# A change to a kernel

A Trainium2 kernel in raw Bass. Each change is traced through the code before it is run; then its result is given, and at the end why.

## The inputs

From the reference program:

~~~python
kernel_name = 'mk_gnn_preln_d2_gnn_r32_8db48f'
~~~

The reference program's inputs, by name, type and shape:

~~~text
x: float32 [625, 512]
src: int32 [10000]
dst: int32 [10000]
edge_type_3: int32 [10000]
node_type_3: int32 [625]
L0_gnn_W_rel: float32 [3, 512, 512]
L0_gnn_b_rel: float32 [3, 512]
L0_gnn_W_self: float32 [3, 512, 512]
L0_gnn_b_self: float32 [3, 512]
L1_gnn_W_qkv: float32 [1536, 512]
L1_gnn_b_qkv: float32 [1536]
L1_gnn_W_ff: float32 [512, 512]
L1_gnn_b_ff: float32 [512]
~~~

## The kernel

This version passes the check below. Parts that the changes do not touch are left out, as marked.

~~~python
from contextlib import ExitStack
import concourse.bass as bass
from concourse import mybir
F32 = mybir.dt.float32
F32R = mybir.dt.float32r
F16 = mybir.dt.float16
F8 = mybir.dt.float8e4
U32 = mybir.dt.uint32
I32 = mybir.dt.int32
ALU = mybir.AluOpType
ACT = mybir.ActivationFunctionType
AX = mybir.AxisListType
P = 128
BIG = 1.0e30
EPS = 1e-5
EXACT16 = 2048
def gnn_kernel(nc, x_d, src_d, dst_d, etype_d, ntype_d, wrel_d, brel_d, wself_d, bself_d,
               wqkv_d, bqkv_d, wff_d, bff_d, out_d):
    N, D = x_d.shape
    E = src_d.shape[0]
    R = wrel_d.shape[0]
    T = wself_d.shape[0]
    DK = 64
    H = D // DK
    KD = D // P
    NT = -(-N // P)
    NP = NT * P
    LAST = N - (NT - 1) * P
    EVEN = LAST // 16 * 16
    EL = 125
    EC = E // EL
# ... lines 32 to 38 stand in the diff
    SORTED = NT + T - 1
    SP = SORTED * P
    KEYS = NT * R * WIN
    SCALE = float(DK) ** -0.5
    BG = 32
    BROWS = 2 * BG + R + T
    NS, NPR = 3, 6
    assert (N, D, E, R, T) == (625, 512, 10000, 3, 3) and EC * EL == E
    with ExitStack() as ctx:
        def sb(name, shape, dt):
            return ctx.enter_context(nc.sbuf_tensor(name, shape, dt))
        def sem(name):
            return ctx.enter_context(nc.semaphore(name))
        xs = sb("xs", [P, NT, D], F32)
        ident = sb("ident", [P, P], F32)
        ident_r = sb("ident_r", [P, P], F32R)
        ident16 = sb("ident16", [P, P], F16)
        bhl = sb("bhl", [BROWS, D], F32R)
        bv_rows = sb("bv_rows", [P, D], F32)
        bff_rows = sb("bff_rows", [P, D], F32)
# ... lines 59 to 66 left out
        cnt6 = sb("cnt6", [BROWS, NP], F32R)
        bqkv_r = sb("bqkv_r", [3 * KD, P], F32)
        bqk = sb("bqk", [P, 2 * KD], F32)
# ... lines 70 to 77 left out
        place_u = sb("place_u", [P, NT], U32)
        stats = sb("stats", [P, NT, 6], F32)
        mv = sb("mv", [P, 2, NT, 2], F32)
# ... lines 81 to 89 left out
        Z_BYTES = 2 * KD * NP * 4
        W_BYTES = 2 * KD * D * 4
        RAW_BYTES = KD * D * 4
        ctx.enter_context(nc.sbuf_tensor("arena", [P, 167936 // 4], F32))
        arena0 = nc.sbuf_base - 167936
        def place(name, offset, shape, dt):
            return nc.alloc_sbuf_tensor_at(name, shape, dt, offset=arena0 + offset)
        o_z1, o_z0 = 0, Z_BYTES
        o_w = 2 * Z_BYTES
# ... lines 99 to 107 stand in the diff
        raw = [place(f"raw{i}", o_raw + i * RAW_BYTES, [P, KD, D], F32) for i in range(2)]
        h16 = place("h16", o_r4, [P, 2, NT, D], F16)
        adjT = place("adjT", o_r4 + 10240, [P, NT, R, NP], F16)
        adjT_res = place("adjT_res", o_r4 + 29440, [P, NT, R, NP], F8)
# ... lines 112 to 116 left out
        picked = place("picked", o_r4 + 55808, [P, 2, NW * G], F32)
        picked_row = place("picked_row", o_r4 + 61504, [P, NW * G], F16)
# ... lines 119 to 125 stand in the diff
        bounds = place("bounds", o_r4 + 64000, [1, 3, 32], I32)
        bounds_f = place("bounds_f", o_r4 + 64384, [1, 4, 32], F32)
        tile_iota = place("tile_iota", o_r4 + 61280, [P, 8], F32)
        full = place("full", o_r4 + 61312, [P, NT], F32)
# ... lines 130 to 137 stand in the diff
        wffT = place("wffT", o_r4 + 49152, [P, 2, KD, D], F32R)
        q_st = place("q_st", o_z0, [P, H, NP], F32R)
# ... lines 140 to 149 left out
        sorted_d = nc.dram_tensor("sorted_rows", [SP, D], F32, kind="Internal").ap()
        self_d = nc.dram_tensor("self_rows", [SP, D], F32, kind="Internal").ap()
        norm_hl = place("norm_hl", o_r4 + 35328, [P, 2, H, DK], F32R)
        banks = ctx.enter_context(nc.psum_tensor("banks", [P, 8, 512], F32))
        s_fill = sem("s_fill")
# ... lines 155 to 157 left out
        s_x = sem("s_x")
        s_bias = sem("s_bias")
# ... lines 160 to 162 left out
        s_raw = [sem("s_raw0"), sem("s_raw1")]
        s_keys = sem("s_keys")
# ... lines 165 to 174 left out
        s_whole = sem("s_whole")
        s_adj = sem("s_adj")
        s_type = sem("s_type")
        s_place = sem("s_place")
# ... lines 179 to 187 stand in the diff
        s_factor = sem("s_factor")
        s_std = sem("s_std")
        s_y0 = sem("s_y0")
        s_y = sem("s_y")
        s_h16hi = sem("s_h16hi")
        s_whi = sem("s_whi")
        s_wlo = sem("s_wlo")
# ... lines 195 to 201 stand in the diff
        s_h16lo = sem("s_h16lo")
        s_mask = sem("s_mask")
# ... lines 204 to 222 left out
        s_xb = sem("s_xb")
        s_fin = sem("s_fin")
# ... lines 225 to 233 stand in the diff
            schedule += [("gemm", 1, it)] + wt_units[3 * it:3 * it + 3]
        schedule += [("wt", 3, 0), ("wt", 3, 1)]
        for it in range(NT):
# ... lines 237 to 240 left out
            if it == 0:
                schedule += [("wt", 3, 2), ("wt", 3, 3)]
# ... lines 243 to 260 stand in the diff
        def m_cols(part):
            return (0, 4 * P) if part == 0 else (4 * P, P)
# ... lines 263 to 271 left out
        for it in range(NT):
# ... lines 273 to 297 left out
        def _(sp):
# ... lines 299 to 301 left out
            sp.dma_start(xs[:, 0:NT - 1, :], x_d[0:(NT - 1) * P, :].rearrange("(t p) d -> p t d", p=P)
                         ).then_inc(s_x, 16)
            sp.dma_start(xs[0:EVEN, NT - 1, :], x_d[(NT - 1) * P:(NT - 1) * P + EVEN, :]).then_inc(s_x, 16)
            sp.dma_start(xs[EVEN:LAST, NT - 1, :], x_d[(NT - 1) * P + EVEN:N, :]).then_inc(s_x, 16)
            sp.wait_ge(s_x, 48)
# ... lines 307 to 327 stand in the diff
                elif q < R + 3:
                    w = wqkv_d[(q - R) * D:(q - R + 1) * D, :].rearrange("(k p) n -> p k n", p=P)
# ... lines 330 to 341 left out
        def _(pool):
# ... lines 343 to 356 left out
            nc.gpsimd.memset(picked[:], 0.0).then_inc(s_fill, 1)
            nc.gpsimd.iota(iota[:], [[1, KEYS]], base=1, channel_multiplier=0,
                           allow_small_or_imprecise_dtypes=True).then_inc(s_fill, 1)
            nc.gpsimd.memset(edge_keys[:], 0.0).then_inc(s_fill, 1)
# ... lines 361 to 367 stand in the diff
                           allow_small_or_imprecise_dtypes=True).then_inc(s_fill, 1)
            nc.gpsimd.iota(full[:], [[P, NT]], base=0, channel_multiplier=0,
                           allow_small_or_imprecise_dtypes=True).then_inc(s_fill, 1)
            pool.wait_ge(s_fill, 17)
# ... lines 372 to 374 left out
            nc.gpsimd.memset(sel6[:], 0.0).then_inc(s_fill, 1)
            nc.gpsimd.memset(mask6[:], 0.0).then_inc(s_fill, 1)
            nc.gpsimd.memset(eps_c[:], EPS).then_inc(s_fill, 1)
            pool.wait_ge(s_fill, 20)
# ... lines 379 to 385 stand in the diff
            pool.wait_ge(s_zero, 16)
            for it in range(NT):
                pool.wait_ge(s_y0, it + 1)
                nc.gpsimd.indirect_dma_start(sorted_d, bass.IndirectOffsetOnAxis(ap=place_u[:, it:it + 1], axis=0),
                                             in0[:, it, :], None).then_inc(s_scat, 16)
            for it in range(NT):
# ... lines 392 to 406 stand in the diff
                pool.wait_ge(s_ln, n + 1)
# ... lines 408 to 415 stand in the diff
                nc.gpsimd.tensor_tensor(xs[:, it, :], xs[:, it, :], bff_rows[:], ALU.add).then_inc(s_xb, 1)
            pool.wait_ge(s_xb, NT)
# ... lines 418 to 431 left out
        def _(act):
            act.dma_start(edges_i[:, 2, :], etype_d.rearrange("(c p) -> c p", p=EL)).then_inc(s_edges, 16)
            act.wait_ge(s_fill, 1)
            act.dma_start(ntype_i[0:NT - 1, :], ntype_d[0:(NT - 1) * P].rearrange("(t p) -> t p", p=P)
# ... lines 436 to 453 stand in the diff
                                     bias=eps_c[:]).then_inc(s_std, 1)
            def store_window(w):
                act.wait_ge(s_slot, G * (w + 1))
                nc.scalar.activation(adjT[:, :, :, w * WIN:(w + 1) * WIN],
                                     banks[:, w % 2, 0:NT * R * WIN].rearrange("p (t r i) -> p t r i", t=NT, r=R),
                                     ACT.Copy).then_inc(s_adj, 1)
            act.wait_ge(s_fill, FILLS)
# ... lines 461 to 480 stand in the diff
                    return
                act.wait_ge(s_unit, number[u] + 1)
                if kind == "h2T":
                    it = u[1]
                    ins = nc.scalar.activation(h2T[:, 0, :, it * P:(it + 1) * P],
# ... lines 486 to 496 stand in the diff
                    if u == ("wt", 0, 0):
                        act.wait_ge(s_mask, len(m_units))
                    to = wqkvT[:, 0, kt, g * D:(g + 1) * D] if g < 3 else wffT[:, 0, kt, :]
                    ins = nc.scalar.activation(to, bank(u), ACT.Copy)
                else:
                    _, a, half = u
# ... lines 503 to 512 left out
            def pipe_copy(u):
                kind, t = u
                act.wait_ge(s_pipe, pipe_no[u] + 1)
                if kind == "turn":
                    to = hsT[:, t % 4]
# ... lines 518 to 541 stand in the diff
                    if n_ln >= 2:
# ... lines 543 to 545 left out
                    n_ln += 1
# ... lines 547 to 554 stand in the diff
                                         scale=rstd[:, 1, it, 1:2]).then_inc(s_y, 1)
# ... lines 556 to 606 left out
        def _(dve):
            links = [0]
            def chain(ins):
                links[0] += 1
                ins.then_inc(s_chain, 1)
                dve.wait_ge(s_chain, links[0])
# ... lines 613 to 652 left out
            def window_bounds():
                dve.wait_ge(s_prep, 4)
                brow = banks[0:1, 3, 0:2 * NW]
                chain(nc.vector.tensor_copy(bounds_f[:, 0:2, 0:NW], brow.rearrange("p (b w) -> p b w", b=2)))
                chain(nc.vector.scalar_tensor_tensor(out=bounds_f[:, 2, 0:NW], in0=bounds_f[:, 0, 0:NW], scalar=1.0,
                                                     in1=bounds_f[:, 1, 0:NW], op0=ALU.add, op1=ALU.max))
                chain(nc.vector.tensor_tensor(bounds_f[:, 3, 0:NW], bounds_f[:, 2, 0:NW], bounds_f[:, 0, 0:NW],
                                              ALU.subtract))
                chain(nc.vector.tensor_reduce(bounds_f[:, 3, NW:NW + 1], bounds_f[:, 3, 0:NW], AX.X, ALU.max))
                nc.vector.tensor_copy(bounds[:, 2, 0:NW + 1], bounds_f[:, 3, 0:NW + 1]).then_inc(s_keys, 1)
                nc.vector.tensor_copy(bounds[:, 0, 0:NW], bounds_f[:, 0, 0:NW]).then_inc(s_keys, 1)
                nc.vector.tensor_copy(bounds[:, 1, 0:NW], bounds_f[:, 2, 0:NW]).then_inc(s_keys, 1)
            def chunk_keys():
                nc.vector.tensor_copy(edge_keys[0:EL, :, 0:EC], banks[0:EL, 2, 192:192 + 2 * EC]
                                      .rearrange("p (k c) -> p k c", k=2)).then_inc(s_keys, 1)
# ... lines 668 to 670 left out
            def type_masks():
                dve.wait_ge(s_prep, 5)
                for t in range(T):
                    nc.vector.tensor_scalar(type_mask[:, :, t], banks[:, 4, 400:400 + NT], float(t), None,
                                            ALU.is_equal).then_inc(s_type, 1)
# ... lines 676 to 688 left out
            def tile_types():
                chain(nc.vector.tensor_scalar(tile_off[:, 0, :], tile_iota[0:1, :], type_base[0:1, 1:2], None,
                                              ALU.is_ge))
                chain(nc.vector.scalar_tensor_tensor(out=tile_off[:, 1, :], in0=tile_iota[0:1, :],
                                                     scalar=type_base[0:1, 2:3], in1=tile_off[:, 0, :],
                                                     op0=ALU.is_ge, op1=ALU.add))
                nc.vector.tensor_scalar(tile_off_i[:], tile_off[:, 1, :], float(KD * D), None, ALU.mult
                                        ).then_inc(s_place, 1)
            def masks():
                dve.wait_ge(s_fill, FILLS)
                dve.wait_ge(s_type, 1 + T)
                for g in range(3):
                    nc.vector.tensor_copy(mask6[:, :, g * BG + R:g * BG + R + T], type_mask[:]
# ... lines 702 to 709 stand in the diff
                nc.vector.scalar_tensor_tensor(out=shift[:, layer, t0:t1], in0=mv[:, layer, t0:t1, 0], scalar=-1.0,
                                               in1=rstd[:, layer, t0:t1, 1], op0=ALU.mult, op1=ALU.mult
                                               ).then_inc(s_factor, 1)
# ... lines 713 to 717 left out
            def hot_group(w):
                par = w % 2
                if w >= 2:
                    dve.wait_ge(s_slot, G * (w - 1))
                nc.vector.tensor_tensor(row_hot[:, par], iota[:, 0:P].unsqueeze(1).broadcast_to([P, G, P]),
                                        picked_row[:, w * G:(w + 1) * G].unsqueeze(2).broadcast_to([P, G, P]),
                                        ALU.is_equal)
                for k in range(G):
                    n = w * G + k
                    key_one_hot(key_hot[:, par, k, :], picked[:, 1, n:n + 1], w).then_inc(s_hot, 1)
# ... lines 728 to 748 left out
            def unit_part(u):
# ... lines 750 to 760 left out
                elif kind == "cnt":
                    half = u[1]
                    cols = slice(half * HALF, (half + 1) * HALF)
                    lo_rows = slice(2 * BG, BROWS)
                    chain(nc.vector.tensor_copy(cnt6[:, cols], b[0:BROWS, 0:HALF]))
                    nc.vector.tensor_tensor(cnt6[lo_rows, cols], b[lo_rows, 0:HALF],
                                            cnt6[lo_rows, cols].bitcast(F32), ALU.subtract).then_inc(s_ufree, 1)
# ... lines 768 to 775 stand in the diff
                    to = (lambda part: wqkvT[:, part, kt, g * D:(g + 1) * D]) if g < 3 else \
                         (lambda part: wffT[:, part, kt, :])
                    nc.vector.tensor_tensor(to(1), b, to(0).bitcast(F32), ALU.subtract).then_inc(s_ufree, 1)
                elif kind == "m":
                    _, it, part = u
                    n = m_units.index(u)
                    c0, cn = m_cols(part)
# ... lines 783 to 824 left out
            dve.wait_ge(s_keys, PICKED)
# ... lines 826 to 858 stand in the diff
                    dve.wait_ge(s_bhi, 1)
# ... lines 860 to 865 stand in the diff
                    dve.wait_ge(s_self, 16 * NT)
# ... lines 867 to 869 left out
                    chain(nc.vector.scalar_tensor_tensor(out=xs[:, it, :], in0=self_sum[:, it, :], scalar=0.0,
                                                         in1=xs[:, it, :], op0=ALU.max, op1=ALU.add))
# ... lines 872 to 880 stand in the diff
                if kind == "smax":
# ... lines 882 to 931 left out
        def _(pe):
# ... lines 933 to 961 left out
            def first_chunks(w):
                if w >= 2:
                    pe.wait_ge(s_adj, w - 1)
                for k in range(G):
# ... lines 966 to 972 stand in the diff
               stop=True, skip_group_check=True)
# ... lines 974 to 978 left out
            def all_chunks():
                with pe.If(widest > G):
                    pe.wait_ge(s_adj, NW)
                    for w in range(NW):
# ... lines 983 to 985 left out
                        mm(banks[:, w % 2, 500:501], ident16[:], ident16[:, 0:1], start=True, stop=True,
                           skip_group_check=True)
                        with pe.Fori(0, count, F):
                            pe.wait_ge(s_further, pe.snap(filled, min_val=1, max_val=1 << 20))
                            pe.reg_add(filled, filled, F)
                            for k in range(F):
                                mm(banks[:, w % 2, 0:KEYS], further_row[:, k, :], further_key[:, k, :],
                                   start=False, stop=True, skip_group_check=True).then_inc(s_taken, 1)
                        mm(banks[:, w % 2, 500:501], ident16[:], ident16[:, 0:1], start=False, stop=True,
                           skip_group_check=True).then_inc(s_again, 1)
# ... lines 996 to 1018 stand in the diff
                kind = u[0]
# ... lines 1020 to 1027 left out
                elif kind == "cnt":
                    half = u[1]
                    cols = slice(half * HALF, (half + 1) * HALF)
# ... lines 1031 to 1035 left out
                    for it in range(NT):
                        a, z = max(it * P, half * HALF), min((it + 1) * P, (half + 1) * HALF)
                        if a < z:
                            mm(b[0:BROWS, a - half * HALF:z - half * HALF], mask6[:, it, :],
                               ident16[:, a - it * P:z - it * P], start=(a == half * HALF), stop=False,
                               skip_group_check=True)
# ... lines 1042 to 1046 left out
                    for r in range(R):
                        for jt in range(NT):
                            ins = mm(b[0:BROWS, 0:HALF], sel6[:, r, :], adjT[:, jt, r, cols], start=False,
                                     stop=(r == R - 1 and jt == NT - 1), skip_group_check=True)
# ... lines 1051 to 1057 stand in the diff
                    def add(adj, pick, start, stop):
                        for n, (p, jt) in enumerate(pick):
                            ins = mm(b[:, 0:HALF], h16[:, p, jt, feats], adj[:, jt, r, cols],
                                     start=(start and n == 0), stop=(stop and n == len(pick) - 1),
                                     skip_group_check=True)
                        return ins
# ... lines 1064 to 1071 left out
                    def add(adj, pick, start, stop):
                        for n, (r, jt) in enumerate(pick):
                            rows = (jt - tiles[0]) * P
                            ins = mm(b[:, rows:rows + P], adj[:, jt, r, it * P:(it + 1) * P], ident16[:],
                                     start=(start and n == 0), stop=(stop and n == len(pick) - 1),
                                     skip_group_check=True)
                        return ins
# ... lines 1079 to 1106 left out
            def gemm(to, lhs, it, weights, c0, cn, start=True):
                n = 0
                for kt in range(KD):
                    for pl, pw in PASSES:
                        ins = mm(to, lhs[:, pl, kt, it * P:(it + 1) * P], weights[:, pw, kt, c0:c0 + cn],
# ... lines 1112 to 1154 stand in the diff
                    it, h = divmod(n, H)
                    if n < H and n % 2 == 0:
# ... lines 1157 to 1243 left out
~~~

## The check

Each version is built for the chip and then run in the instruction-level simulator with its race detector on. The run must end, and the outputs must be finite and agree with the reference within bounds. A version can fail by a data race, a semaphore race, a deadlock, NaN or inf, wrong values, a read of memory that it has not written, or a refusal by the build. The simulator fills memory that was never written with NaN and refuses most reads of bytes that still belong to an earlier tile.

## Change 1, to the kernel above

~~~diff
--- before.py
+++ after.py
@@ -32,7 +32,6 @@
     WIN = 32
     NW = NP // WIN
     G, F = 6, 1
-    PIPE_FROM, PIPE_OVER = 8, 11
     HALF = NP // 2
     NK = N + N % 2
     KEY_COLS = (HALF, NK - HALF)
@@ -99,9 +98,13 @@
         o_raw = o_w + 2 * W_BYTES
         o_r4 = o_raw + 2 * RAW_BYTES + 2048
         o_ss = o_r4 + 4 * 4 * D * 2 * 4
-        hs = place("hs", o_z1, [P, SORTED, D], F32)
+        HS = 5
+        hs = place("hs", o_z1, [P, HS, D], F32)
+        y0 = [place("y0_hi", o_ss, [P, NT, D], F32R), place("y0_lo", o_z1 + 10240, [P, NT, D], F32R)]
         w_self = place("w_self", o_w, [P, T * KD * D], F32)
         hsT = place("hsT", o_w + T * KD * D * 4, [P, 4, KD, P], F32)
+        hT = [place("hT_hi", o_w + 16384, [P, KD, NP], F32R), place("hT_lo", o_z0 + 10240, [P, KD, NP], F32R)]
+        w0 = [place("w0_hi", o_raw + RAW_BYTES, [P, KD, D], F32R), place("w0_lo", o_raw, [P, KD, D], F32R)]
         zT = [place("zT_even", o_z0, [P, 2, KD, NP], F32R), place("zT_odd", o_z1, [P, 2, KD, NP], F32R)]
         h2T = place("h2T", o_z1, [P, 2, KD, NP], F32R)
         w_hl = [place(f"w_hl{i}", o_w + i * W_BYTES, [P, 2, KD, D], F32R) for i in range(2)]
@@ -119,7 +122,7 @@
         pick = place("pick", o_r4 + 56768, [EC, NW, G], F32)
         pick_iota = place("pick_iota", o_r4 + 57248, [EC, NW, G], F32)
         tiles_i = place("tiles_i", o_r4 + 57728, [EC, 2, EL], I32)
-        mcount = place("mcount", o_r4 + 39040, [P, 2, 512], F32)
+        mcount = place("mcount", o_r4 + 54400, [P, 2, 512], F32)
         edges_f = place("edges_f", o_r4 + 58752, [EC, 3, EL], F32)
         below = place("below", o_r4 + 60256, [P, P], F32)
         ones = place("ones", o_r4 + 60768, [P, P], F32)
@@ -130,8 +133,10 @@
         above = place("above", o_r4 + 61344, [P, T, NT], F32)
         place_f = place("place_f", o_r4 + 61408, [P, NT, T], F32)
         place_n = place("place_n", o_r4 + 61472, [P, NT], F32)
-        zero_rows = place("zero_rows", o_ss, [P, D], F32)
-        mlog = place("mlog", o_r4 + 43136, [P, 2, 512], F32)
+        zero_fill = adjT_res[:].rearrange("p t r i -> p (t r i)").bitcast(F32)
+        adj32 = place("adj32", o_r4 + 39040, [P, NT, NP], F32R)
+        res32 = place("res32", o_r4 + 51840, [P, NT, P], F32R)
+        mlog = place("mlog", o_r4 + 58496, [P, 2, 512], F32)
         self_sum = place("self_sum", o_ss, [P, NT, D], F32)
         in0 = place("in0", o_z0, [P, NT, D], F32)
         wqkvT = place("wqkvT", o_r4, [P, 2, KD, 3 * D], F32R)
@@ -179,9 +184,15 @@
         s_wself = [sem(f"s_wself{t}") for t in range(T)]
         s_zero = sem("s_zero")
         s_scat = sem("s_scat")
-        s_hs = [sem("s_hs0"), sem("s_hs1")]
+        s_hs = [sem(f"s_hs{i}") for i in range(5)]
         s_pipe = sem("s_pipe")
         s_pcopy = sem("s_pcopy")
+        s_plow = sem("s_plow")
+        s_w0hi = sem("s_w0hi")
+        s_w0lo = sem("s_w0lo")
+        s_conv = sem("s_conv")
+        s_res = sem("s_res")
+        s_agg = sem("s_agg")
         s_kept = sem("s_kept")
         s_self = sem("s_self")
         s_var = sem("s_var")
@@ -195,7 +206,6 @@
         s_unit = sem("s_unit")
         s_uhi = sem("s_uhi")
         s_ufree = sem("s_ufree")
-        s_gemm = sem("s_gemm")
         s_acc = sem("s_acc")
         s_mc = sem("s_mc")
         s_ln = sem("s_ln")
@@ -225,9 +235,9 @@
         s_out = [sem("s_out0"), sem("s_out1")]
         def z_units(r):
             return [("z", r, dt, half) for dt in range(KD) for half in range(2)]
-        schedule = [("cnt", 0, 0), ("cnt", 1, 0)] + z_units(0) + z_units(1)
+        schedule = [("cnt", 0, 0), ("cnt", 1, 0)] + z_units(1)
         for it in range(NT):
-            schedule += [("gemm", 0, it), ("m", it, 0), ("m", it, 1)]
+            schedule += [("agg", 0, it), ("m", it, 0), ("m", it, 1)]
         schedule += z_units(2)
         wt_units = [("wt", g, kt) for g in range(3) for kt in range(KD)]
         for it in range(NT):
@@ -243,18 +253,20 @@
         schedule += [("v", 0, 0), ("v", 1, 0), ("h2T", 3, 0), ("v", 2, 0), ("h2T", 4, 0), ("v", 3, 0), ("v", 4, 0)]
         schedule += [("k", a, half) for a in range(KD) for half in range(2)]
         schedule += [("q", a, half) for a in range(KD) for half in range(2)]
-        ring = [u for u in schedule if u[0] not in ("gemm", "sum", "ln")]
+        ring = [u for u in schedule if u[0] not in ("gemm", "agg", "sum", "ln")]
         number = {u: n for n, u in enumerate(ring)}
         def bank(u):
             return banks[:, 5 + number[u] % 3, :]
-        pipe_side = {w: [] for w in range(NW)}
-        pipe_side[PIPE_FROM] += [("turn", 0), ("turn", 1)]
+        front = [("hturn", 0), ("hturn", 1), ("y", 0), ("win", 0), ("hturn", 2), ("y", 1), ("hturn", 3), ("win", 1),
+                 ("hturn", 4), ("y", 2), ("win", 2), ("y", 3), ("win", 3), ("y", 4), ("win", 4), ("turn", 0), ("turn", 1)]
         for t in range(SORTED):
-            pipe_side[PIPE_FROM + t * PIPE_OVER // SORTED] += [("self", t)] + [("turn", t + 2)] * (t + 2 < SORTED)
-        pipe = [u for w in range(NW) for u in pipe_side[w]]
+            front += [("win", w) for w in range(5 + 2 * t, 7 + 2 * t if t < SORTED - 1 else NW)]
+            front += [("self", t)] + [("turn", t + 2)] * (t + 2 < SORTED)
+        pipe = [u for u in front if u[0] != "win"]
         pipe_no = {u: n for n, u in enumerate(pipe)}
+        low_done = {u: n + 1 for n, u in enumerate(u for u in pipe if u[0] in ("hturn", "y"))}
         def pipe_bank(u):
-            return banks[:, 2 + pipe_no[u] % 3, :]
+            return banks[:, 5 + pipe_no[u] % 3, :]
         act_units = [u for u in ring if u[0] in ("z", "wt", "h2T", "q", "k")]
         act_done = {u: n + 1 for n, u in enumerate(act_units)}
         m_units = [u for u in ring if u[0] == "m"]
@@ -307,21 +319,26 @@
             def self_weights(t):
                 sp.dma_start(w_self[:, t * KD * D:(t + 1) * KD * D].rearrange("p (k n) -> p k n", k=KD),
                              wself_d[t].rearrange("(k p) n -> p k n", p=P)).then_inc(s_wself[t], 16)
+            def sorted_rows(t):
+                sp.dma_start(hs[:, t % HS, :], sorted_d[t * P:(t + 1) * P, :]).then_inc(s_hs[t % HS], 16)
             self_weights(0)
             sp.wait_ge(s_scat, 16 * NT)
-            for half, (t0, t1) in enumerate(((0, 2), (2, SORTED))):
-                sp.dma_start(hs[:, t0:t1, :], sorted_d[t0 * P:t1 * P, :].rearrange("(t p) d -> p t d", p=P)
-                             ).then_inc(s_hs[half], 16)
+            for t in range(HS):
+                sorted_rows(t)
             self_weights(1)
+            sp.wait_ge(s_pipe, pipe_no[("y", NT - 1)] + 1)
             self_weights(2)
-            for q in range(R + 4):
-                if q == 2:
+            for q in range(1, R + 4):
+                if q == 3:
                     for t in range(SORTED):
                         sp.wait_ge(s_pcopy, pipe_no[("self", t)] + 1)
-                        sp.dma_start(self_d[t * P:(t + 1) * P, :], hs[:, t, :]).then_inc(s_kept, 16)
-                if q >= 2 and q - 2 < R:
-                    sp.wait_ge(s_wlo, KD * (q - 1))
-                elif q >= 2:
+                        sp.dma_start(self_d[t * P:(t + 1) * P, :], hs[:, t % HS, :]).then_inc(s_kept, 16)
+                        if t + HS < SORTED:
+                            sp.wait_ge(s_kept, 16 * (t + 1))
+                            sorted_rows(t + HS)
+                if 3 <= q < R + 2:
+                    sp.wait_ge(s_wlo, KD * (q - 2))
+                elif q >= R + 2:
                     sp.wait_ge(s_unit, number[("wt", q - 2 - R, KD - 1)] + 1)
                 if q < R:
                     w = wrel_d[q].rearrange("(k p) n -> p k n", p=P)
@@ -361,7 +378,7 @@
             pool.wait_ge(s_fill, 4)
             nc.gpsimd.tensor_copy(ident16[:], ident[:]).then_inc(s_fill, 1)
             nc.gpsimd.tensor_copy(ident_r[:], ident[:]).then_inc(s_ident, 1)
-            nc.gpsimd.memset(zero_rows[:], 0.0).then_inc(s_fill, 1)
+            nc.gpsimd.memset(zero_fill, 0.0).then_inc(s_fill, 1)
             nc.gpsimd.memset(ones[:], 1.0).then_inc(s_fill, 1)
             nc.gpsimd.memset(type_base[:], 0.0).then_inc(s_fill, 1)
             nc.gpsimd.iota(tile_iota[:], [[1, 8]], base=0, channel_multiplier=0,
@@ -379,7 +396,7 @@
             for r in range(R):
                 nc.gpsimd.memset(sel6[:, r, r:BROWS:BG], 1.0).then_inc(s_fill, 1)
             def weights_lo(q, kt):
-                pool.wait_ge(s_whi, q + 1)
+                pool.wait_ge(s_whi, q)
                 nc.gpsimd.tensor_tensor(w_hl[q % 2][:, 1, kt], raw[q % 2][:, kt],
                                         w_hl[q % 2][:, 0, kt].bitcast(F32), ALU.subtract).then_inc(s_wlo, 1)
             pool.wait_ge(s_place, 1)
@@ -392,15 +409,9 @@
                 pool.wait_ge(s_h16hi, it + 1)
                 nc.gpsimd.tensor_tensor(h16[:, 1, it, :], in0[:, it, :], h16[:, 0, it, :], ALU.subtract
                                         ).then_inc(s_h16lo, 1)
-            for kt in range(KD):
-                weights_lo(0, kt)
-            pool.wait_ge(s_kept, 16 * SORTED)
-            for it in range(NT):
-                nc.gpsimd.indirect_dma_start(self_sum[:, it, :], None, self_d,
-                                             bass.IndirectOffsetOnAxis(ap=place_u[:, it:it + 1], axis=0)
-                                             ).then_inc(s_self, 16)
-            for kt in range(KD):
-                weights_lo(1, kt)
+            for q in range(1, R):
+                for kt in range(KD):
+                    weights_lo(q, kt)
             for n, u in enumerate(m_units):
                 _, it, part = u
                 c0, cn = m_cols(part)
@@ -408,8 +419,12 @@
                 pool.wait_ge(s_ufree, number[u] + 1)
                 nc.gpsimd.tensor_tensor(mask_add[:, it, c0:c0 + cn], mask_add[:, it, c0:c0 + cn],
                                         mlog[:, n % 2, 0:cn], ALU.subtract).then_inc(s_mask, 1)
-            for kt in range(KD):
-                weights_lo(2, kt)
+            pool.wait_ge(s_kept, 16 * SORTED)
+            pool.wait_ge(s_agg, NT)
+            for it in range(NT):
+                nc.gpsimd.indirect_dma_start(self_sum[:, it, :], None, self_d,
+                                             bass.IndirectOffsetOnAxis(ap=place_u[:, it:it + 1], axis=0)
+                                             ).then_inc(s_self, 16)
             for it in range(NT):
                 pool.wait_ge(s_bias, BIASES_IN)
                 pool.wait_ge(s_y, it + 1)
@@ -436,18 +451,19 @@
                           ).then_inc(s_nodes, 16)
             act.dma_start(ntype_i[NT - 1:NT, 0:LAST], ntype_d[(NT - 1) * P:N].rearrange("(t p) -> t p", t=1)
                           ).then_inc(s_nodes, 16)
-            act.dma_start(bqkv_r[:], bqkv_d.rearrange("(o p) -> o p", p=P)).then_inc(s_bias, 16)
+            act.dma_start(raw[0][:], wrel_d[0].rearrange("(k p) n -> p k n", p=P)).then_inc(s_raw[0], 16)
             act.wait_ge(s_b0, 1)
             for g in range(3):
                 act.dma_start(b_raw[g * BG:g * BG + R, :], brel_d).then_inc(s_bias, 16)
                 act.dma_start(b_raw[g * BG + R:g * BG + R + T, :], bself_d).then_inc(s_bias, 16)
+            act.dma_start(bqkv_r[:], bqkv_d.rearrange("(o p) -> o p", p=P)).then_inc(s_bias, 16)
             def weights_hi(q):
                 act.wait_ge(s_raw[q % 2], 16 * (q // 2 + 1))
-                if q < 2:
-                    act.wait_ge(s_pipe, len(pipe))
-                else:
-                    act.wait_ge(s_gemm, q - 1)
+                act.wait_ge(s_pipe, len(pipe))
                 nc.scalar.activation(w_hl[q % 2][:, 0], raw[q % 2][:], ACT.Copy).then_inc(s_whi, 1)
+            def first_hi(kt):
+                act.wait_ge(s_raw[0], 16)
+                nc.scalar.activation(w0[0][:, kt], raw[0][:, kt], ACT.Copy).then_inc(s_w0hi, 1)
             def standard_deviation(layer, t0, t1, count):
                 act.wait_ge(s_var, count)
                 nc.scalar.activation(rstd[:, layer, t0:t1, 0], mv[:, layer, t0:t1, 1], ACT.Sqrt,
@@ -461,20 +477,22 @@
             nc.scalar.activation(warm[:, 0:1], eps_c[:], ACT.Sqrt)
             act.wait_ge(s_x, 48)
             act.dma_start(sorted_d.rearrange("(t p) d -> p t d", p=P),
-                          zero_rows[:].unsqueeze(1).broadcast_to([P, SORTED, D])).then_inc(s_zero, 16)
-            store_window(0)
-            standard_deviation(0, 0, NT, 1)
-            act.wait_ge(s_factor, 1)
+                          zero_fill[:, 0:D].unsqueeze(1).broadcast_to([P, SORTED, D])).then_inc(s_zero, 16)
             def rows0(it):
+                act.wait_ge(s_factor, 1 if it < 2 else 2)
                 nc.scalar.activation(in0[:, it, :], xs[:, it, :], ACT.Relu, bias=shift[:, 0, it:it + 1],
                                      scale=rstd[:, 0, it, 1:2]).then_inc(s_y0, 1)
             def h16_hi(it):
                 act.wait_ge(s_y0, it + 1)
                 nc.scalar.activation(h16[:, 0, it, :], in0[:, it, :], ACT.Copy).then_inc(s_h16hi, 1)
-            for it in range(NT):
-                rows0(it)
-            act.dma_start(bv_rows[:], bqkv_d[2 * D:3 * D].partition_broadcast(P)).then_inc(s_bias, 16)
-            act.dma_start(bff_rows[:], bff_d.partition_broadcast(P)).then_inc(s_bias, 16)
+            first_hi(0)
+            first_hi(1)
+            standard_deviation(0, 0, 2, 1)
+            first_hi(2)
+            rows0(0)
+            rows0(1)
+            first_hi(3)
+            standard_deviation(0, 2, NT, 2)
             def unit_part(u):
                 kind = u[0]
                 if kind not in ("z", "wt", "h2T", "q", "k"):
@@ -486,11 +504,12 @@
                                                bank(u).rearrange("p (k i) -> p k i", k=KD), ACT.Relu)
                 elif kind == "z":
                     _, r, dt, half = u
-                    if u == ("z", 0, 0, 0):
+                    if u == ("z", 1, 0, 0):
                         act.wait_ge(s_h16lo, NT)
-                    if u == ("z", 1, 0, 0):
+                    if u == ("z", 2, 0, 0):
                         act.wait_ge(s_kept, 16 * SORTED)
-                    ins = nc.scalar.activation(zT[r % 2][:, 0, dt, half * HALF:(half + 1) * HALF],
+                        act.wait_ge(s_agg, NT)
+                    ins = nc.scalar.activation(zT[(r + 1) % 2][:, 0, dt, half * HALF:(half + 1) * HALF],
                                                bank(u)[:, 0:HALF], ACT.Copy)
                 elif kind == "wt":
                     _, g, kt = u
@@ -518,24 +537,44 @@
                     if t >= 4:
                         act.wait_ge(s_pipe, pipe_no[("self", t - 4)] + 1)
                     ins = nc.scalar.activation(to, pipe_bank(u).rearrange("p (k i) -> p k i", k=KD), ACT.Copy)
+                elif kind == "hturn":
+                    ins = nc.scalar.activation(hT[0][:, :, t * P:(t + 1) * P],
+                                               pipe_bank(u).rearrange("p (k i) -> p k i", k=KD), ACT.Copy)
+                elif kind == "y":
+                    ins = nc.scalar.activation(y0[0][:, t, :], pipe_bank(u), ACT.Copy)
                 else:
-                    ins = nc.scalar.activation(hs[:, t, :], pipe_bank(u), ACT.Copy)
+                    ins = nc.scalar.activation(hs[:, t % HS, :], pipe_bank(u), ACT.Copy)
                 ins.then_inc(s_pcopy, 1)
-            for w in range(NW):
-                if w >= 1:
-                    for u in pipe_side[w - 1]:
-                        pipe_copy(u)
-                    store_window(w)
+            for u in front:
+                if u == ("y", 0):
+                    for it in range(2, NT):
+                        rows0(it)
+                if u[0] != "win":
+                    pipe_copy(u)
+                    continue
+                w = u[1]
+                store_window(w)
+                if w == 2:
+                    act.dma_start(bv_rows[:], bqkv_d[2 * D:3 * D].partition_broadcast(P)).then_inc(s_bias, 16)
+                    act.dma_start(bff_rows[:], bff_d.partition_broadcast(P)).then_inc(s_bias, 16)
                 if w == 4:
                     act.wait_ge(s_bias, BIASES_IN)
                     nc.scalar.activation(bhl[:], b_raw, ACT.Copy).then_inc(s_bhi, 1)
                 if 9 <= w < 9 + NT:
                     h16_hi(w - 9)
-            weights_hi(0)
+            weights_hi(1)
+            weights_hi(2)
             n_ln = 0
             for u in schedule:
-                if u in (("z", 1, 0, 0), ("z", 2, 0, 0)):
-                    weights_hi(u[1])
+                if u[0] == "agg":
+                    n = u[2]
+                    if n == 0:
+                        act.wait_ge(s_whole, 1)
+                    else:
+                        act.wait_ge(s_agg, n)
+                        act.wait_ge(s_res, n)
+                    nc.scalar.activation(res32[:], adjT_res[:, :, 0, n * P:(n + 1) * P], ACT.Copy).then_inc(s_res, 1)
+                    continue
                 if u[0] == "m":
                     cn = m_cols(u[2])[1]
                     act.wait_ge(s_mc, n_ln + 1)
@@ -547,8 +586,8 @@
                     continue
                 if u[0] == "ln":
                     it = u[1]
-                    standard_deviation(1, it, it + 1, 2 + it)
-                    act.wait_ge(s_factor, 2 + it)
+                    standard_deviation(1, it, it + 1, 3 + it)
+                    act.wait_ge(s_factor, 3 + it)
                     if it >= 2:
                         act.wait_ge(s_unit, number[("h2T", it - 2, 0)] + 1)
                     nc.scalar.activation(ybuf[:, it % 2, :], xs[:, it, :], ACT.Identity, bias=shift[:, 1, it:it + 1],
@@ -702,8 +741,8 @@
                                           ).then_inc(s_keys, 1)
             def biases():
                 dve.wait_ge(s_prep, 7)
-                nc.vector.tensor_copy(bqk[:, 0:KD], banks[:, 5, KD:2 * KD]).then_inc(s_keys, 1)
-                nc.vector.tensor_scalar(bqk[:, KD:2 * KD], banks[:, 5, 0:KD], -SCALE, None, ALU.mult
+                nc.vector.tensor_copy(bqk[:, 0:KD], banks[:, 2, 400 + KD:400 + 2 * KD]).then_inc(s_keys, 1)
+                nc.vector.tensor_scalar(bqk[:, KD:2 * KD], banks[:, 2, 400:400 + KD], -SCALE, None, ALU.mult
                                         ).then_inc(s_keys, 1)
             def factors(layer, t0, t1):
                 chain(nc.vector.reciprocal(rstd[:, layer, t0:t1, 1], rstd[:, layer, t0:t1, 0]))
@@ -768,8 +807,8 @@
                 elif kind == "z":
                     _, r, dt, half = u
                     cols = slice(half * HALF, (half + 1) * HALF)
-                    nc.vector.tensor_tensor(zT[r % 2][:, 1, dt, cols], b[:, 0:HALF],
-                                            zT[r % 2][:, 0, dt, cols].bitcast(F32), ALU.subtract
+                    nc.vector.tensor_tensor(zT[(r + 1) % 2][:, 1, dt, cols], b[:, 0:HALF],
+                                            zT[(r + 1) % 2][:, 0, dt, cols].bitcast(F32), ALU.subtract
                                             ).then_inc(s_ufree, 1)
                 elif kind == "wt":
                     _, g, kt = u
@@ -826,33 +865,68 @@
             dve.wait_ge(s_fill, 11)
             chain(nc.vector.tensor_scalar(picked_row[:], picked[:, 0, :], 1.0, None, ALU.add))
             node_types()
+            def statistics0(t0, t1):
+                for it in range(t0, t1):
+                    ins = nc.vector.bn_stats(stats[:, it, :], xs[:, it, :])
+                return ins
+            def moments0(t0, t1):
+                for it in range(t0, t1):
+                    ins = nc.vector.bn_aggr(mv[:, 0, it, :], stats[:, it, :])
+                ins.then_inc(s_var, 1)
+            def first_lo(kt):
+                dve.wait_ge(s_w0hi, kt + 1)
+                nc.vector.tensor_tensor(w0[1][:, kt], raw[0][:, kt], w0[0][:, kt].bitcast(F32), ALU.subtract
+                                        ).then_inc(s_w0lo, 1)
+            def pipe_low(u):
+                kind, it = u
+                dve.wait_ge(s_pcopy, pipe_no[u] + 1)
+                if kind == "hturn":
+                    cols = slice(it * P, (it + 1) * P)
+                    ins = nc.vector.tensor_tensor(hT[1][:, :, cols], pipe_bank(u).rearrange("p (k i) -> p k i", k=KD),
+                                                  hT[0][:, :, cols].bitcast(F32), ALU.subtract)
+                else:
+                    ins = nc.vector.tensor_tensor(y0[1][:, it, :], pipe_bank(u), y0[0][:, it, :].bitcast(F32),
+                                                  ALU.subtract)
+                ins.then_inc(s_plow, 1)
+            dve.wait_ge(s_x, 48)
+            chain(statistics0(0, 2))
+            moments0(0, 2)
+            type_masks()
+            statistics0(2, 3)
+            first_lo(0)
+            dve.wait_ge(s_std, 1)
+            factors(0, 0, 2)
+            for kt in range(1, KD):
+                first_lo(kt)
+            chain(statistics0(3, NT))
+            moments0(2, NT)
+            pipe_low(("hturn", 0))
+            dve.wait_ge(s_std, 2)
+            factors(0, 2, NT)
             hot_group(0)
-            type_masks()
-            dve.wait_ge(s_x, 48)
-            for it in range(NT):
-                ins = nc.vector.bn_stats(stats[:, it, :], xs[:, it, :])
-            chain(ins)
-            for it in range(NT):
-                ins = nc.vector.bn_aggr(mv[:, 0, it, :], stats[:, it, :])
-            ins.then_inc(s_var, 1)
+            pipe_low(("hturn", 1))
             dve.wait_ge(s_fill, FILLS)
             sorted_places()
-            dve.wait_ge(s_std, 1)
-            factors(0, 0, NT)
             hot_group(1)
-            tile_types()
-            window_bounds()
-            chunk_keys()
             asked = dve.alloc_register(name="asked_dve")
             dve.reg_mov(asked, F)
-            for w in range(NW):
+            for u in front[2:]:
+                if u[0] in ("hturn", "y"):
+                    pipe_low(u)
+                if u[0] != "win":
+                    continue
+                w = u[1]
+                if w < NW - 2:
+                    hot_group(w + 2)
                 if w == 3:
+                    tile_types()
+                    window_bounds()
+                    chunk_keys()
+                if w == 4:
+                    masks()
+                if w == 6:
                     dve.wait_ge(s_keys, EDGE_KEYS)
                     widest = dve.value_load(bounds[0:1, 2, NW:NW + 1], min_val=1, max_val=EC)
-                if w < NW - 2:
-                    hot_group(w + 2)
-                if w == 4:
-                    masks()
                 if w == 8:
                     biases()
                 if w == 10:
@@ -860,6 +934,8 @@
                     nc.vector.tensor_tensor(bhl[BG:BG + R + T, :], b_raw[BG:BG + R + T, :],
                                             bhl[BG:BG + R + T, :].bitcast(F32), ALU.subtract).then_inc(s_blo, 1)
             all_groups()
+            dve.wait_ge(s_adj, NW)
+            nc.vector.tensor_copy(adj32[:], adjT[:, :, 0, :]).then_inc(s_conv, 1)
             for u in schedule:
                 if u[0] == "sum":
                     it = u[1]
@@ -872,9 +948,9 @@
                     statistics(1, it).then_inc(s_var, 1)
                 elif u[0] == "ln":
                     it = u[1]
-                    dve.wait_ge(s_std, 2 + it)
+                    dve.wait_ge(s_std, 3 + it)
                     factors(1, it, it + 1)
-                elif u[0] != "gemm":
+                elif u[0] not in ("gemm", "agg"):
                     unit_part(u)
             for step in attention:
                 kind, n = step
@@ -966,7 +1042,6 @@
                     pe.wait_ge(s_hot, w * G + k + 1)
                     mm(banks[:, w % 2, 0:KEYS], row_hot[:, w % 2, k, :], key_hot[:, w % 2, k, :],
                        start=(k == 0), stop=True, skip_group_check=True).then_inc(s_slot, 1)
-            first_chunks(0)
             pe.wait_ge(s_type, 1 + T)
             pe.wait_ge(s_fill, FILLS)
             mm(banks[:, 4, 420:420 + NT * T], below[:], type_mask[:].rearrange("p n t -> p (n t)"), start=True,
@@ -996,23 +1071,43 @@
             def pipe_unit(u):
                 kind, t = u
                 n = pipe_no[u]
+                b = pipe_bank(u)
                 if n >= 3:
-                    pe.wait_ge(s_pcopy, n - 2)
-                if kind == "turn":
-                    pe.wait_ge(s_hs[0 if t < 2 else 1], 16)
+                    gone = pipe[n - 3]
+                    if gone in low_done:
+                        pe.wait_ge(s_plow, low_done[gone])
+                    else:
+                        pe.wait_ge(s_pcopy, n - 2)
+                if kind == "hturn":
+                    pe.wait_ge(s_y0, t + 1)
                     for kt in range(KD):
-                        ins = nc.tensor.transpose(pipe_bank(u)[:, kt * P:(kt + 1) * P], hs[:, t, kt * P:(kt + 1) * P],
+                        ins = nc.tensor.transpose(b[:, kt * P:(kt + 1) * P], in0[:, t, kt * P:(kt + 1) * P], ident[:])
+                elif kind == "y":
+                    pe.wait_ge(s_pcopy, pipe_no[("hturn", t)] + 1)
+                    for n, (pl, pw) in enumerate(PASSES):
+                        if pl == 1:
+                            pe.wait_ge(s_plow, low_done[("hturn", t)])
+                        for kt in range(KD):
+                            if t == 0 and n < 2:
+                                pe.wait_ge(s_w0lo if pw else s_w0hi, kt + 1)
+                            ins = mm(b, hT[pl][:, kt, t * P:(t + 1) * P], w0[pw][:, kt, :],
+                                     start=(n == 0 and kt == 0), stop=(n == 2 and kt == KD - 1))
+                elif kind == "turn":
+                    pe.wait_ge(s_hs[t % HS], 16 * (t // HS + 1))
+                    for kt in range(KD):
+                        ins = nc.tensor.transpose(b[:, kt * P:(kt + 1) * P], hs[:, t % HS, kt * P:(kt + 1) * P],
                                                   ident[:])
                 else:
                     pe.wait_ge(s_wself[min(t, T - 1)], 16)
                     pe.wait_ge(s_pcopy, pipe_no[("turn", t)] + 1)
                     for kt in range(KD):
-                        ins = mm(pipe_bank(u), hsT[:, t % 4, kt, :], w_self[:, bass.ds(offsets[t] + kt * D, D)],
+                        ins = mm(b, hsT[:, t % 4, kt, :], w_self[:, bass.ds(offsets[t] + kt * D, D)],
                                  start=(kt == 0), stop=(kt == KD - 1))
                 ins.then_inc(s_pipe, 1)
             def take_bank(u):
                 if number[u] == 0:
                     pe.wait_ge(s_keys, BIASES)
+                    pe.wait_ge(s_pcopy, len(pipe))
                 if number[u] >= 3:
                     pe.wait_ge(s_ufree, number[u] - 2)
             def unit(u):
@@ -1051,7 +1146,7 @@
                 elif kind == "z":
                     _, r, dt, half = u
                     cols = slice(half * HALF, (half + 1) * HALF)
-                    if (r, dt, half) == (0, 0, 0):
+                    if (r, dt, half) == (1, 0, 0):
                         pe.wait_ge(s_h16lo, NT)
                     feats = slice(dt * P, (dt + 1) * P)
                     pairs = [(p, jt) for jt in range(NT) for p in range(2)]
@@ -1112,43 +1207,60 @@
                                  start=(start and n == 0), stop=(n == 3 * KD - 1), skip_group_check=True)
                         n += 1
                 return ins
-            for w in range(NW):
-                if w:
-                    first_chunks(w)
-                if w == 2:
+            for u in front:
+                if u[0] != "win":
+                    pipe_unit(u)
+                    continue
+                w = u[1]
+                first_chunks(w)
+                if w == 4:
                     pe.wait_ge(s_keys, EDGE_KEYS)
                     pe.wait_ge(s_place, 2)
                     widest = pe.value_load(bounds[0:1, 2, NW:NW + 1], min_val=1, max_val=EC)
                     _, offsets = nc.values_load_multi_w_load_instructions(
                         tile_off_i[0:1, 0:SORTED], engines=(pe.engine,), min_val=0, max_val=(T - 1) * KD * D,
                         skip_runtime_bounds_check_because="the vector engine worked them out")
-                for u in pipe_side[w]:
-                    pipe_unit(u)
                 if w == 6:
                     pe.wait_ge(s_bias, BIASES_IN)
-                    nc.tensor.transpose(banks[:, 5, 0:3 * KD], bqkv_r[:], ident[0:3 * KD, 0:3 * KD]
+                    nc.tensor.transpose(banks[:, 2, 400:400 + 3 * KD], bqkv_r[:], ident[0:3 * KD, 0:3 * KD]
                                         ).then_inc(s_prep, 1)
+            def aggregate(it):
+                if it == 0:
+                    pe.wait_ge(s_conv, 1)
+                    pe.wait_ge(s_plow, len(low_done))
+                pairs = [(jt, p) for jt in range(NT) for p in range(2)]
+                def add(adj, c0, pick, start):
+                    for n, (jt, p) in enumerate(pick):
+                        ins = mm(banks[:, it, :], adj[:, jt, c0:c0 + P], y0[p][:, jt, :], start=(start and n == 0),
+                                 stop=False, skip_group_check=True)
+                    return ins
+                add(adj32, it * P, pairs[:-1], True)
+                with pe.If(widest > EXACT16 // EL):
+                    pe.wait_ge(s_res, it + 1)
+                    add(res32, 0, pairs, False)
+                add(adj32, it * P, pairs[-1:], False).then_inc(s_agg, 1)
             all_chunks()
             for u in schedule:
                 if u[0] in ("sum", "ln"):
+                    continue
+                if u[0] == "agg":
+                    aggregate(u[2])
                     continue
                 if u[0] != "gemm":
                     unit(u)
                     continue
                 _, r, it = u
                 if it == 0:
-                    pe.wait_ge(s_wlo, KD * (r + 1))
+                    pe.wait_ge(s_wlo, KD * r)
                     pe.wait_ge(s_ufree, number[("z", r, KD - 1, 1)] + 1)
-                if r == 0:
+                if r == 1:
                     if it == 0:
                         pe.wait_ge(s_blo, 1)
-                    mm(banks[:, it, :], cnt6[:, it * P:(it + 1) * P], bhl[:], start=True, stop=False,
+                    mm(banks[:, it, :], cnt6[:, it * P:(it + 1) * P], bhl[:], start=False, stop=False,
                        skip_group_check=True)
-                ins = gemm(banks[:, it, :], zT[r % 2], it, w_hl[r % 2], 0, D, start=False)
+                ins = gemm(banks[:, it, :], zT[(r + 1) % 2], it, w_hl[r % 2], 0, D, start=False)
                 if r == R - 1:
                     ins.then_inc(s_acc, 1)
-                elif it == NT - 1:
-                    ins.then_inc(s_gemm, 1)
             for step in attention:
                 kind, n = step
                 if kind == "score":
~~~

### Trace

1. Hunks in order.
 - PIPE_* constants go.
 - `hs` shrinks to 5 slots. New `y0`, `hT`, `w0` overlay o_ss, o_z1+10240, o_w+16384, o_z0+10240 and both raw buffers.
 - `mcount` and `mlog` move. `zero_fill` aliases `adjT_res`. `adj32` and `res32` are new.
 - `s_hs` becomes five; `s_plow`, `s_w0hi`, `s_w0lo`, `s_conv`, `s_res`, `s_agg` are added and `s_gemm` goes.
 - `schedule` loses z(0) and gemm(0) and gains "agg". `front` interleaves windows with the pipe, which moves from banks 2-4 to 5-7.
 - SP: slot-wise loads and stores, q starts at 1.
 - Pool: `zero_fill`, `weights_lo` for q=1,2, later gather.
 - ACT: raw[0] load, `first_hi`, split deviation, `front`, `res32`.
 - DVE: biases from bank 2, split statistics, `first_lo`, `pipe_low`, `adj32`.
 - PE: hturn/y units, `aggregate`, gemm from r=1.

2. Do the overlays fit? With NT=5, KD=4, NP=640: Z_BYTES=20480, W_BYTES=16384, RAW_BYTES=8192. So o_z0=20480, o_w=40960, o_raw=73728, o_r4=92160, o_ss=157696. `y0_hi` is 10240 bytes and ends at 167936, the arena's end. `hs` takes o_z1+0..10240 and `y0_lo` 10240..20480. `in0` and `hT_lo` halve o_z0. `adjT_res` is 9600 bytes (29440..39040), `adj32` 12800 to 51840, `res32` 2560 to 54400, `mcount` to 58496, `mlog` to 62592. The new buffers meet without overlap.

3. `hT_hi` covers o_w+16384..26624: w_self type 2 (16384..24576) and hsT slot 0 (24576..26624). Can either be overwritten early? `self_weights(2)` follows `sp.wait_ge(s_pipe, pipe_no[("y", NT - 1)] + 1)`. Turn 0 is after y4 on PE, and ACT copies it only after its `s_pipe` count. The Trainium skill's TensorE page says MATMULs complete in program order, so y4 has read `hT_hi`; DVE's reads precede y4 through `s_plow`. Closed on both.

4. `w0_hi` is raw[1], `w0_lo` is raw[0], written in place by `first_lo`. ACT reads raw[0][kt] before `s_w0hi` reaches kt+1, and DVE waits for that. Loads q=1 and q=2 come after the y4 wait. q=3 waits `s_wlo`≥4, q=4 waits 8, q=5 waits the unit wt(0,3). Counts: weights_hi(1) wants s_raw[1]≥16, weights_hi(2) wants s_raw[0]≥32, and the second increment is issued only after the first was consumed. For y(0), the `n < 2` test covers both `w0` parts if PASSES is ordered (0,0),(0,1),(1,0). That tuple is left out, and nothing printed contradicts it.

5. Start-up, is there a cycle? ACT: first_hi 0,1; deviation waits s_var 1; first_hi 2; rows0(0),(1) wait s_factor 1; first_hi 3; deviation waits s_var 2. DVE: moments (s_var 1), type masks, first_lo(0) needs s_w0hi 1, then s_std 1, factors (1), first_lo(1..3), moments (s_var 2), pipe_low(hturn 0), s_std 2, factors (2). ACT's rows0(2..4), before y0's copy, want factor 2; DVE needs only hturn0's copy before giving it. DVE's hturn1 needs ACT's second copy, which comes before those rows. No cycle here. Layer 1 counts start at 3: s_var, s_std and s_factor each stand at 2, so 3+it agrees.

6. `front` by hand. Pipe: hturn0=0, hturn1=1, y0=2, hturn2=3, y1=4. hturn2 reuses bank 5 after s_plow≥1; y1 reuses bank 6 after s_plow≥2. Win0: DVE makes hot_group(2), which waits s_slot 6, supplied by PE's win0 from the already made group 0. Win3: DVE runs tile_types, window_bounds and chunk_keys; PE asks for them after first_chunks(4), whose group was made at DVE's win2. Last: t=6 takes windows 17..19, so all 20 occur once. Self/turn drain through `s_pcopy`, and `take_bank` waits `s_pcopy` = len(pipe) before bank 5 passes to the ring.

7. SP slots: turn 5 sits after self(3). Store 0, wait s_kept 16, reload 5 into slot 0; store 1, wait 32, reload 6. With one store outstanding at each wait, partial DMA counts cannot mix. Turn 5 asks s_hs[0]≥32. The wait for self(2) weights cannot block these, since `self_weights(2)` is issued before the loop.

8. Bias moves from bank 5 to bank 2 columns 400..411. Could PE write it while DVE reads chunk keys there? PE waited EDGE_KEYS at w=4, before w=6, and DVE's `s_prep` 7 guards the read. `agg` reuses bank 2 only after `cnt` waited BIASES. The hidden preparation matmuls' banks cannot all be confirmed.

9. `zero_fill`: Pool memsets the whole 9600 bytes, counted in `s_fill`; ACT's DMA follows the FILLS wait, and the memset still contributes one count. So ACT's read of `adjT_res` into `res32` meets written bytes even when residuals are skipped.

10. `adj32` overwrites the one-hot area after `s_adj` NW. Each store waited `s_slot`, so PE has finished those windows; DVE ran `all_groups` first. That function's body is left out, so its path for widest > G cannot be walked. `res32` n=0 waits `s_whole`; n≥1 waits `s_agg` n, so PE has left the previous tile. PE waits `s_res` it+1 inside the If, and ACT issues each copy without needing the same agg. No deadlock.

11. Aggregation maths: `adj32[:, jt, i]` as stationary and `y0[p][:, jt, :]` as moving sum over j into bank it; start only at the first matmul. The bias matmul and gemm at r=1 now use `start=False`, so relation 0 stays. Hi and lo parts both enter. Banks 0-4 get no other first matmul between, as ring units use 5-7; the PSUM page confines the clearing to one bank.

12. zT: r=1 goes to o_z0 over `in0`/`hT_lo`, after s_h16lo NT and PE's y units. r=2 goes to o_z1 over `hs`/`y0_lo`, after s_kept 112 and s_agg 5. Neither buffer is reused, which covers the loss of `s_gemm`. The gather into `self_sum` over `y0_hi` waits `s_agg` NT. `mcount`/`mlog` land on preparation data consumed long before; wt overwrites follow `s_mask`.

13. No fault follows from the printed lines. The riskiest new access is z(2) and the gather overwriting `y0`, closed by `act.wait_ge(s_agg, NT)` and `pool.wait_ge(s_agg, NT)`. Residual doubt rests on PASSES order, hidden bank use and `all_groups`. The forecast is that the check should pass.

Verdict before the run: it passes the check (chance of passing: 73 in 100).

### Result

The version passed the check.

## Why change 1 passed

A near version read memory that it had not written, or went out of bounds:

~~~text
RuntimeError: Attempt to read data for sbuf tensor adj32_89 (id: 84) accessed memory that's potentially conflicting with
  - mlog_91 (line 95, 
~~~

From that version to this one:

~~~diff
--- before.py
+++ after.py
@@ -123,5 +123,5 @@
         pick_iota = place("pick_iota", o_r4 + 57248, [EC, NW, G], F32)
         tiles_i = place("tiles_i", o_r4 + 57728, [EC, 2, EL], I32)
-        mcount = place("mcount", o_r4 + 39040, [P, 2, 512], F32)
+        mcount = place("mcount", o_r4 + 54400, [P, 2, 512], F32)
         edges_f = place("edges_f", o_r4 + 58752, [EC, 3, EL], F32)
         below = place("below", o_r4 + 60256, [P, P], F32)
@@ -137,5 +137,5 @@
         adj32 = place("adj32", o_r4 + 39040, [P, NT, NP], F32R)
         res32 = place("res32", o_r4 + 51840, [P, NT, P], F32R)
-        mlog = place("mlog", o_r4 + 43136, [P, 2, 512], F32)
+        mlog = place("mlog", o_r4 + 58496, [P, 2, 512], F32)
         self_sum = place("self_sum", o_ss, [P, NT, D], F32)
         in0 = place("in0", o_z0, [P, NT, D], F32)
~~~

The danger lies in reusing bytes across interleaved work. The schedule runs `("agg", 0, it), ("m", it, 0), ("m", it, 1)`, so the mask units of tile 0 come before the aggregation of tiles 1 to 4 in the order that each engine follows. Each `aggregate(it)` reads `adj32` for every `jt`, so `adj32` must survive until the last one.

`adj32` holds 5 × 640 × 4 = 12800 bytes, from 39040 to 51840 past `o_r4`. `res32` follows to 54400. In this version `mcount` takes 54400 to 58496 and `mlog` 58496 to 62592, so neither touches `adj32`. Both end before `bounds` at 64000.

The near version had `mcount` at 39040 to 43136 and `mlog` at 43136 to 47232, both inside `adj32`. Its message names a read of `adj32` conflicting with `mlog`; likely that is a PE matmul of a later tile, after the mask unit's write. The message, cut off as printed, names neither instruction, and the write line is left out.

The rule comes from the message and the code: the simulator refuses most reads, as the old tile, of bytes that a later tile has taken. The two `place` lines are the only difference shown. Here `wffT` reuses the moved bytes only behind `act.wait_ge(s_mask, len(m_units))`.

On a chip. No chip run of this version is shown, and a pass in the simulator leaves that open.

The trace in hindsight. The forecast was right. Step 2 decided it: the ends 51840, 54400, 58496 and 62592 recount correctly. The trace never set those extents against the interleaving of `agg` and `m`, which makes an overlap fatal, and step 13 named another access as the riskiest.

Step 12 is false in "Neither buffer is reused, which covers the loss of `s_gemm`". `q_st` is placed at `o_z0` and `h2T` at `o_z1`. What holds is that no second relation writes either `zT` buffer. The removed wait also stood before writing `w_hl[q % 2]`. Relation 0 no longer passes through `w_hl`, so each of its buffers is written for one relation only, and `act.wait_ge(s_pipe, len(pipe))` closes the pipe's earlier reads of those bytes.

Step 4 rested on the left-out PASSES, step 10 on left-out one-hot offsets and `all_groups`. The pass shows no fault there in the run made; a branch that the inputs did not take stays not run.

To carry over. When a change adds a buffer that every trip of an interleaved loop reads, compare its byte range with the scratch buffers written by the units between those trips, not only with the other new buffers.
